# A change to a kernel

A Trainium2 kernel in raw Bass. Each change is traced through the code before it is run; then its result is given, and at the end why.

## The inputs

The reference program's inputs, by name, type and shape:

~~~text
L0_attn_x: float32 [8, 512, 128]
L0_attn_ln1_g: float32 [128]
L0_attn_ln1_b: float32 [128]
L0_attn_Wq: float32 [128, 1024]
L0_attn_Wk: float32 [128, 1024]
L0_attn_Wv: float32 [128, 1024]
L0_attn_Wo: float32 [1024, 128]
L0_attn_ln2_g: float32 [128]
L0_attn_ln2_b: float32 [128]
L0_attn_Wf1: float32 [128, 512]
L0_attn_Wf2: float32 [512, 128]
L0_ffn_gate_w: float32 [128, 8]
L0_ffn_gate_b: float32 [8]
L0_ffn_w1: float32 [8, 128, 512]
L0_ffn_b1: float32 [8, 512]
L0_ffn_w2: float32 [8, 512, 128]
L0_ffn_b2: float32 [8, 128]
~~~

## The kernel

This version passes the check below. Parts that the changes do not touch are left out, as marked.

~~~python
from contextlib import ExitStack
import concourse.bass as bass
from concourse import mybir
F32 = mybir.dt.float32
F32R = mybir.dt.float32r
BF16 = mybir.dt.bfloat16
U32 = mybir.dt.uint32
I32 = mybir.dt.int32
ALU = mybir.AluOpType
ACT = mybir.ActivationFunctionType
AX = mybir.AxisListType
P = 128
B, T, D = 8, 512, 128
CH = T // P
H, DH = 16, 64
PAIRS = H // 2
DV1 = DH + 1
NF = 4
F = NF * P
E = 8
TOKENS = B * T
EPS_LN = 1e-5
EPS_DEN = 1e-6
REGION = TOKENS + P
# ... lines 25 to 34 left out
def build(nc, x_d, ln1_g, ln1_b, wq_d, wk_d, wv_d, wo_d, ln2_g, ln2_b, wf1_d, wf2_d,
# ... lines 36 to 39 left out
    with ExitStack() as ctx:
        def sb(name, shape, dt=F32):
            return ctx.enter_context(nc.sbuf_tensor(name, shape, dt))
        def sem(name):
            return ctx.enter_context(nc.semaphore(name))
        wq = [sb(f"wq_{k}", [P, H * DH], F32R) for k in ("hi", "lo")]
        wk = [sb(f"wk_{k}", [P, H * DH], F32R) for k in ("hi", "lo")]
        wv = [sb(f"wv_{k}", [P, H * DH], F32R) for k in ("hi", "lo")]
        wo = [sb(f"wo_{k}", [P, PAIRS * D], F32R) for k in ("hi", "lo")]
# ... lines 49 to 57 left out
        before = sb("before", [P, P], BF16)
        ones_b = sb("ones_b", [P, P], BF16)
        cols = sb("cols", [P, 4])
        neg_half = sb("neg_half", [P, CH])
        iota_e = sb("iota_e", [P, E])
        gw = sb("gw", [P, E])
        gb = sb("gb", [P, E])
        v_aug = sb("v_aug", [P, CH * H * DV1])
        va = v_aug[:, :].rearrange("p (c h j) -> p c h j", c=CH, h=H)
        hT = [[sb(f"hT{n}_{k}", [P, T], F32R) for k in ("hi", "lo")] for n in range(2)]
# ... lines 68 to 74 stand in the diff
        def take(n, back=None):
            if back is not None:
                spot[0] = back
            a = spot[0]
# ... lines 79 to 82 left out
        qT = [take(T) for _ in range(2)]
        kT = [take(T) for _ in range(2)]
        ktok = chunks(take(T))
        am = [chunks(take(T)) for _ in range(2)]
        on = chunks(take(T))
        e_q, e_k = take(T), take(T)
        xln = chunks(take(T))
        xres = chunks(take(T))
        h32 = take(T)
        g32 = [take(T) for _ in range(2)]
        behind = spot[0]
        x1 = chunks(take(T))
        xx1 = chunks(take(T))
        colT = take(T)
# ... lines 97 to 102 left out
        yb = [take(D) for _ in range(2)]
        yw = [take(D) for _ in range(RING)]
        x3_all = take(B * T)
        xc = x3_all.rearrange("p (b c d) -> p b c d", b=B, c=CH)
        zs = [chunks(take(T)) for _ in range(2)]
        assert spot[0] <= WORK * T
        z = [v_aug[:, n * 2 * T:(n + 1) * 2 * T].rearrange("p (c k d) -> p c k d", c=CH, k=2) for n in range(2)]
        sc = [chunks(v_aug[:, n * T:(n + 1) * T]) for n in (4, 5)]
        oc = [chunks(v_aug[:, n * T:(n + 1) * T]) for n in (6, 7)]
# ... lines 112 to 116 left out
        den = sb("den", [P, 4])
        rden = sb("rden", [P, 4])
        lg = sb("lg", [P, CH, E])
        lmax = sb("lmax", [P, CH])
        pe_ = sb("gate_exp", [P, CH, E])
        top = sb("top", [P, CH, 8])
        topi = sb("topi", [P, CH, 8], U32)
# ... lines 124 to 130 stand in the diff
        slot = sb("slot", [P, 2, CH], U32)
        dest = sb("dest", [P, CH, 2])
        cnt = sb("cnt", [P, E])
        nt = sb("nt", [P, E])
# ... lines 135 to 142 left out
        padi = sb("padi", [P, E], U32)
        pcol = sb("pcol", [P, 1])
# ... lines 145 to 147 left out
        bank = [ctx.enter_context(nc.psum_tensor(f"bank{n}", [P, 512], F32)) for n in range(8)]
        bkA, bkB, bkC, bkE, bkF, bkG, bkH, bkY = bank
        ld_stage = [sem(f"ld_stage{n}") for n in range(2)]
        ld_w, ld_small, ld_b1, ld_w2, ld_b2 = (sem(n) for n in ("ld_w", "ld_small", "ld_b1", "ld_w2", "ld_b2"))
        ld_xln, ld_xres = sem("ld_xln"), sem("ld_xres")
        cst, cst_dve, whi, wlo, w1hi, w1lo = (sem(n) for n in ("cst", "cst_dve", "whi", "wlo", "w1hi", "w1lo"))
        q_mm, k_mm, v_mm, sc_mm, kt_mm, u_mm, o_mm, ot_mm, wo_mm = (
            sem(n) for n in ("q_mm", "k_mm", "v_mm", "sc_mm", "kt_mm", "u_mm", "o_mm", "ot_mm", "wo_mm"))
        q_relu, q_exp, k_relu, k_exp, v_sb, kt_sb, ot_hi, yT_sb = (
            sem(n) for n in ("q_relu", "q_exp", "k_relu", "k_exp", "v_sb", "kt_sb", "ot_hi", "yT_sb"))
        q_phi, k_phi, a_msk, s_part, s_sb, o_den, o_sb, ot_lo = (
            sem(n) for n in ("q_phi", "k_phi", "a_msk", "s_part", "s_sb", "o_den", "o_sb", "ot_lo"))
        ln_st, ln_mv, ln_ve, ln_r, ln_x = ([sem(f"{a}{n}") for n in range(3)]
                                           for a in ("ln_st", "ln_mv", "ln_ve", "ln_r", "ln_x"))
        f1_mm, yt_mm, h2_mm, ff1_mm, ff2_mm, y2_mm, x3_mm, gate_mm, rank_mm = (
            sem(n) for n in ("f1_mm", "yt_mm", "h2_mm", "ff1_mm", "ff2_mm", "y2_mm", "x3_mm", "gate_mm", "rank_mm"))
# ... lines 164 to 171 stand in the diff
        res_st = [sem(f"res_st{n}") for n in range(RING)]
        xt_mm, l1_mm, ht_mm, l2_mm, xt_hi, xt_lo, hb_sb, ht_a, ht_v, yb_sb, yw_sb = (
            sem(n) for n in ("xt_mm", "l1_mm", "ht_mm", "l2_mm", "xt_hi", "xt_lo", "hb_sb", "ht_a", "ht_v", "yb_sb",
                             "yw_sb"))
        ld_x3 = sem("ld_x3")
        ld_z = [sem(f"ld_z{n}") for n in range(2)]
        z_sum, c_sb, c_st, c_mv, c_ve, c_r, c_nb, c_out = (
            sem(n) for n in ("z_sum", "c_sb", "c_st", "c_mv", "c_ve", "c_r", "c_nb", "c_out"))
        out_st = [sem(f"out_st{n}") for n in range(2)]
        def x_of(b):
            return x_d[bass.ds(b, 1), :, :].rearrange("o (c p) d -> p (o c) d", p=P)
# ... lines 183 to 189 stand in the diff
        @block.sync
        def _(sp):
            sp.dma_start(xln, x_of(0)).then_inc(ld_xln, 16)
            sp.dma_start(cols[:, 0:1], ln1_g.rearrange("(p o) -> p o", o=1)).then_inc(ld_small, 16)
# ... lines 194 to 197 left out
            sp.dma_start(v_aug[:, 3072:4096].rearrange("p (t n) -> p t n", t=PAIRS),
                         wo_d.rearrange("(t p) n -> p t n", p=P)).then_inc(ld_w, 16)
            sp.dma_start(stage[:, 0, :], wf1_d).then_inc(ld_stage[0], 16)
            sp.dma_start(stage[:, 1, :].rearrange("p (t n) -> p t n", t=NF),
# ... lines 202 to 209 left out
            sp.dma_start(w2[:, :].rearrange("p (e t n) -> p e t n", e=E, t=NF),
# ... lines 211 to 226 left out
            def store_x3(b):
                sp.wait_ge(ln_x[2], b + 1)
                sp.dma_start(x3_d[bass.ds(b * T, T), :].rearrange("(c p) d -> p c d", p=P),
                             routed[:, :, 0, 0:D]).then_inc(x3_st, 16)
# ... lines 231 to 245 left out
            sp.wait_ge(sct, 16 * 2 * CH * B)
# ... lines 247 to 255 left out
            sp.wait_ge(x3_st, 16 * B)
# ... lines 257 to 281 left out
            for n in range(2):
                sp.wait_ge(out_st[n], 16 * (B // 2))
        @block.tensor
        def _(pe):
# ... lines 286 to 289 left out
            def blk(c, n=P):
                return slice(c * n, (c + 1) * n)
            ALLT = slice(0, T)
            def turn(out, src):
                for c in range(CH):
                    mm = pe.transpose(out[:, blk(c)], src(c), ident[:, :])
                return mm
            def q_proj(par, p):
                split3(bkA[:, :], wq, blk(p), hT[par], ALLT).then_inc(q_mm, 1)
            def k_proj(par, p):
                split3(bkB[:, :], wk, blk(p), hT[par], ALLT).then_inc(k_mm, 1)
            def v_proj(par, half, c):
# ... lines 302 to 304 left out
                pe.matmul(out, h[0][:, blk(c)], wv[1][:, blk(half, 512)], start=False, stop=True).then_inc(v_mm, 1)
            def front_t(b):
                pe.wait_ge(ln_x[0], b + 1)
                turn(bkE, lambda c: xln[:, c, :]).then_inc(f1_mm, 1)
            def otr():
                turn(bkC, lambda c: on[:, c, :]).then_inc(ot_mm, 1)
            def wo_acc(p):
                split3(bkY[:, :], wo, blk(p), oT, ALLT, first=(p == 0), last=(p == PAIRS - 1)).then_inc(wo_mm, 1)
            def y_t(b, out):
                pe.wait_ge(yT_sb, b + 1)
                turn(out, lambda c: colT[:, blk(c)]).then_inc(yt_mm, 1)
# ... lines 316 to 318 left out
            def ffn1(b, f, out):
                if f == 0:
                    pe.wait_ge(h2_lo, b + 1)
                split3(out[:, :], wf1, blk(f), h2T, ALLT).then_inc(ff1_mm, 1)
            def ffn2(b, out):
                for f in range(NF):
                    pe.wait_ge(g_lo, b * NF + f + 1)
                    g = [gT[0][:, f, :], gT[1][:, f, :]]
                    mm = split3(out[:, :], wf2, blk(f), g, ALLT, first=(f == 0), last=(f == NF - 1))
                mm.then_inc(ff2_mm, 1)
            def y2_t(b, out):
                pe.wait_ge(y2_sb, b + 1)
                turn(out, lambda c: colT[:, blk(c)]).then_inc(y2_mm, 1)
            def x3_t(b, out):
                pe.wait_ge(ln_x[2], b + 1)
                turn(out, lambda c: routed[:, c, 0, 0:D]).then_inc(x3_mm, 1)
            def gate(b, out):
                pe.wait_ge(x3T_sb, b + 1)
                for c in range(CH):
                    mm = pe.matmul(out[:, blk(c, E)], colT[:, blk(c)], gw[:, :], start=True, stop=True)
                mm.then_inc(gate_mm, 1)
# ... lines 340 to 347 stand in the diff
                begin = first and p == 0
                nxt = not (last and p == PAIRS - 1)
                npar = par if p < PAIRS - 1 else 1 - par
                pe.wait_ge(q_phi, g + 1)
                pe.wait_ge(k_phi, g + 1)
# ... lines 353 to 361 stand in the diff
                    hs = slice(h * DH, (h + 1) * DH)
                    for c in range(CH):
                        mm = pe.matmul((bkE, bkF)[h][:, blk(c)], kT[cur][hs, blk(c)], qT[cur][hs, blk(c)],
                                       start=True, stop=True)
# ... lines 366 to 374 stand in the diff
                for c in range(CH - 1):
                    for h in range(2):
                        hs = slice(h * DH, (h + 1) * DH)
# ... lines 378 to 392 stand in the diff
                    front_t(b + 1)
                if not first:
                    if p == 1:
# ... lines 396 to 412 stand in the diff
                if not begin:
                    pe.wait_ge(ot_lo, g)
                    if p == 1 and not first:
                        pe.wait_ge(yT_sb, b)
                    wo_acc((p - 1) % PAIRS)
# ... lines 418 to 427 stand in the diff
                    v_proj(par, 1, p)
# ... lines 429 to 434 stand in the diff
            pe.wait_ge(cst, CST_ALL)
            front_t(0)
            pe.wait_ge(h_lo, 1)
            pe.wait_ge(wlo, 4)
            q_proj(0, 0)
            k_proj(0, 0)
# ... lines 441 to 445 left out
            with pe.Fori(1, B - 2, 2) as b:
                sequence(b, 1, False, False)
                sequence(b + 1, 0, False, False)
            sequence(B - 1, 1, False, True)
            b = B - 1
            pe.wait_ge(o_sb, 2 * B * PAIRS)
# ... lines 452 to 457 stand in the diff
            ffn1(b, 1, bkB)
            ffn1(b, 2, bkG)
            ffn1(b, 3, bkH)
            ffn2(b, bkC)
            y2_t(b, bkY)
            x3_t(b, bkA)
            gate(b, bkB)
# ... lines 465 to 468 left out
            X, L, M, Y = bank[0:2], bank[2:4], bank[4:6], bank[6:8]
            def expert(t):
                return pe.value_load(tile_e[0:1, bass.ds(t, 1)], min_val=0, max_val=E - 1)
            def rows_t(t0, n, reuse):
# ... lines 473 to 477 left out
                pe.transpose(X[n % 2][:, 0:P], xg[n][:, 0:D], ident[:, :]).then_inc(xt_mm, 1)
# ... lines 479 to 486 left out
            def hidden_t(t, n, reuse):
# ... lines 488 to 490 left out
                for f in range(NF):
                    mm = pe.transpose(M[n % 2][:, blk(f)], hb[n % 2][:, blk(f)], ident[:, :])
                mm.then_inc(ht_mm, 1)
            def layer2(t, n, e, reuse):
# ... lines 495 to 497 left out
                for f in range(NF):
                    mm = pe.matmul(Y[n % 2][:, 0:D], hTe[n % 2][:, blk(f)], w2[:, bass.ds(e * F + f * D, D)],
                                   start=(f == 0), stop=(f == NF - 1))
                mm.then_inc(l2_mm, 1)
# ... lines 502 to 519 left out
        def _(act):
            def copy(out, src):
                return act.activation(out, src, ACT.Copy)
            def y_copy(b):
                act.wait_ge(wo_mm, PAIRS * (b + 1))
                copy(colT, bkY[:, :]).then_inc(yT_sb, 1)
            def h2_copy(b):
                act.wait_ge(h232_sb, b + 1)
                copy(h2T[0][:, :], h32).then_inc(h2_hi, 1)
            def gelus(b, fs, banks):
                for f in fs:
                    if f >= 2:
                        act.wait_ge(g_lo, b * NF + f - 1)
                    act.wait_ge(ff1_mm, b * NF + f + 1)
                    act.activation(g32[f % 2], banks[f][:, :], ACT.Gelu).then_inc(gelu_sb, 1)
            def y2_copy(b, src):
                act.wait_ge(ff2_mm, b + 1)
                copy(colT, src[:, :]).then_inc(y2_sb, 1)
            def x3_copy(b, src):
                act.wait_ge(x3_mm, b + 1)
                copy(colT, src[:, :]).then_inc(x3T_sb, 1)
            def gate_exp(b):
                act.wait_ge(lg_st, 2 * (b + 1))
                act.activation(pe_[:, :, :], lg[:, :, :], ACT.Exp).then_inc(ex_sb, 1)
# ... lines 544 to 546 left out
            def q_exps(g):
                act.wait_ge(q_mm, g + 1)
                act.activation(e_q, bkA[:, :], ACT.Relu, scale=-1.0).then_inc(q_relu, 1)
                act.wait_ge(q_relu, g + 1)
                act.activation(e_q, e_q, ACT.Exp, scale=-1.0).then_inc(q_exp, 1)
            def k_exps(g):
                act.wait_ge(k_mm, g + 1)
                act.activation(e_k, bkB[:, :], ACT.Relu, scale=-1.0).then_inc(k_relu, 1)
                act.wait_ge(k_relu, g + 1)
                act.activation(e_k, e_k, ACT.Exp, scale=-1.0).then_inc(k_exp, 1)
            def v_copy(n, half, c):
                act.wait_ge(v_mm, n)
                copy(va[:, c, half * 8:(half + 1) * 8, 0:DH],
                     bkC[:, :].rearrange("p (h j) -> p h j", h=8)).then_inc(v_sb, 1)
            def step(b, par, p, first, last):
                g = b * PAIRS + p
# ... lines 563 to 566 left out
                if not (last and p == PAIRS - 1):
                    act.wait_ge(q_phi, g + 1)
                    q_exps(g + 1)
                    act.wait_ge(k_phi, g + 1)
# ... lines 571 to 574 left out
                    act.wait_ge(h32_sb, b + 2)
                    copy(hT[1 - par][0][:, :], h32).then_inc(h_hi, 1)
                if not first:
                    if p == 0:
# ... lines 579 to 596 stand in the diff
            def sequence(b, par, first, last):
                for p in range(PAIRS):
                    step(b, par, p, first, last)
            act.wait_ge(ld_w, 64)
# ... lines 601 to 614 left out
            with act.Fori(1, B - 2, 2) as b:
                sequence(b, 1, False, False)
                sequence(b + 1, 0, False, False)
            sequence(B - 1, 1, False, True)
# ... lines 619 to 626 left out
            X, M = bank[0:2], bank[4:6]
            HALF = F // 2
            def rows_hi(t, n, reuse):
# ... lines 630 to 632 left out
                copy(xT[n % 2][0][:, :], X[n % 2][:, 0:P]).then_inc(xt_hi, 1)
# ... lines 634 to 638 left out
            def weigh(t, n):
                act.wait_ge(yb_sb, t + 1)
                act.activation(yw[n], yb[n % 2], ACT.Copy, scale=xg[n][:, D + 1:D + 2]).then_inc(yw_sb, 1)
# ... lines 642 to 667 left out
        def _(dve):
# ... lines 669 to 672 left out
            def ln_stats(k, src, i):
                for c in range(CH):
                    ins = dve.bn_stats(stats[k][:, c, :], src[:, c, :])
                ins.then_inc(ln_st[k], 1)
                apart(dve)
                dve.wait_ge(ln_st[k], i + 1)
                for c in range(CH):
                    ins = dve.bn_aggr(mv[k][:, c, :], stats[k][:, c, :])
                ins.then_inc(ln_mv[k], 1)
            def ln_apply(k, out, src, i):
                dve.wait_ge(ln_r[k], i + 1)
                for c in range(CH):
                    ins = dve.tensor_scalar(out(c), src[:, c, :], mv[k][:, c, 0:1], rstd[k][:, c:c + 1],
                                            ALU.subtract, ALU.mult)
                ins.then_inc(ln_x[k], 1)
# ... lines 688 to 694 left out
            def front_scale(b, reuse):
# ... lines 696 to 698 left out
                dve.tensor_scalar(h32, bkE[:, :], cols[:, 0:1], cols[:, 1:2], ALU.mult, ALU.add).then_inc(h32_sb, 1)
# ... lines 700 to 703 left out
            def residual1(b, src):
                dve.wait_ge(yt_mm, b + 1)
                dve.wait_ge(ld_xres, 16 * (b + 1))
                dve.tensor_tensor(x1, bank_chunks(src), xres, ALU.add).then_inc(x1_sb, 1)
                dve.wait_ge(x1_sb, b + 1)
                dve.tensor_tensor(xx1, x1, xres, ALU.add).then_inc(xx_sb, 1)
                ln_stats(1, x1, b)
            def norm2(b):
                dve.wait_ge(xx_sb, b + 1)
                ln_apply(1, lambda c: x1[:, c, :], x1, b)
            def scale2(b, src, fronts):
                dve.wait_ge(h2_mm, b + 1)
                dve.wait_ge(h_lo, fronts)
                dve.tensor_scalar(h32, src[:, :], cols[:, 2:3], cols[:, 3:4], ALU.mult, ALU.add).then_inc(h232_sb, 1)
            def low2(b):
                dve.wait_ge(h2_hi, b + 1)
                dve.wait_ge(h232_sb, b + 1)
                low(h2T[1][:, :], h32, h2T[0][:, :]).then_inc(h2_lo, 1)
            def split_g(b, fs):
                for f in fs:
                    dve.wait_ge(gelu_sb, b * NF + f + 1)
                    dve.tensor_copy(gT[0][:, f, :], g32[f % 2]).then_inc(g_hi, 1)
                for f in fs:
                    dve.wait_ge(g_hi, b * NF + f + 1)
                    low(gT[1][:, f, :], g32[f % 2], gT[0][:, f, :]).then_inc(g_lo, 1)
            def residual2(b, src):
                dve.wait_ge(y2_mm, b + 1)
                dve.tensor_tensor(xx1, bank_chunks(src), xx1, ALU.add).then_inc(s3_sb, 1)
                dve.wait_ge(s3_sb, b + 1)
                ln_stats(2, xx1, b)
            def norm3(b):
                ln_apply(2, lambda c: routed[:, c, 0, 0:D], xx1, b)
            def logits(b, src):
                dve.wait_ge(gate_mm, b + 1)
# ... lines 738 to 744 stand in the diff
                                  ALU.subtract).then_inc(lg_st, 1)
            def top2(b):
                apart(dve)
                dve.wait_ge(ex_sb, b + 1)
                for c in range(CH):
                    ins = dve.max(top[:, c, :], pe_[:, c, :])
                ins.then_inc(tp, 1)
                apart(dve)
                dve.wait_ge(tp, TP_STEPS * b + 1)
                for c in range(CH):
                    ins = dve.max_index(topi[:, c, :], top[:, c, :], pe_[:, c, :])
                dve.tensor_tensor(wsum[:, :], top[:, :, 0], top[:, :, 1], ALU.add).then_inc(tp, 1)
                dve.wait_ge(tp, TP_STEPS * b + 2)
                dve.reciprocal(wsum[:, :], wsum[:, :])
                for k in range(2):
                    ins = dve.tensor_tensor(onehot[:, k, :, :],
                                            topi[:, :, k:k + 1].broadcast_to([P, CH, E]),
                                            iota_e[:, :].unsqueeze(1).broadcast_to([P, CH, E]), ALU.is_equal)
                ins.then_inc(tp, 1)
                dve.wait_ge(tp, TP_STEPS * b + 3)
                dve.tensor_tensor(routed[:, :, :, D + 1], top[:, :, 0:2],
                                  wsum[:, :].unsqueeze(2).broadcast_to([P, CH, 2]), ALU.mult)
# ... lines 767 to 788 stand in the diff
            def q_phis(g, gp):
                dve.wait_ge(q_exp, g + 1)
                phi(qT[gp], bkA, e_q).then_inc(q_phi, 1)
            def k_phis(g, gp):
                dve.wait_ge(k_exp, g + 1)
                phi(kT[gp], bkB, e_k).then_inc(k_phi, 1)
# ... lines 795 to 797 left out
            def normalise(g, bk, half):
                dve.wait_ge(o_mm, 2 * g + half + 1)
                o4 = bk[:, 0:4 * DV1].rearrange("p (x j) -> p x j", x=4)
                i = 4 * g + 2 * half
                dve.tensor_scalar(den[:, :], o4[:, :, DH], EPS_DEN, None, ALU.max).then_inc(o_den, 1)
                dve.wait_ge(o_den, i + 1)
                dve.reciprocal(rden[:, :], den[:, :]).then_inc(o_den, 1)
                dve.wait_ge(o_den, i + 2)
                dve.tensor_tensor(on[:, 2 * half:2 * half + 2, :].rearrange("p c (h j) -> p (c h) j", h=2),
                                  o4[:, :, 0:DH], rden[:, :].unsqueeze(2).broadcast_to([P, 4, DH]),
                                  ALU.mult).then_inc(o_sb, 1)
# ... lines 809 to 821 stand in the diff
                ins.then_inc(s_sb, 1)
            def step(b, par, p, first, last):
                g = b * PAIRS + p
                nxt = not (last and p == PAIRS - 1)
                for h in range(2):
                    dve.wait_ge(sc_mm, 2 * g + h + 1)
# ... lines 828 to 846 stand in the diff
                    front_scale(b + 1, True)
# ... lines 848 to 862 stand in the diff
                if p == 1 and not last:
                    front_apply(b + 1)
# ... lines 865 to 872 stand in the diff
                    dve.wait_ge(w1hi, p + 1)
                    low(w1[1][:, p * F:(p + 1) * F], stage[:, p % 2, :], w1[0][:, p * F:(p + 1) * F]).then_inc(w1lo, 1)
# ... lines 875 to 883 stand in the diff
            front_scale(0, False)
            for n, w in enumerate((wq, wk)):
                dve.wait_ge(whi, n + 1)
                low(w[1][:, :], v_aug[:, n * 1024:(n + 1) * 1024], w[0][:, :]).then_inc(wlo, 1)
# ... lines 888 to 892 left out
            dve.memset(va[:, :, :, DH:DV1], 1.0).then_inc(cst_dve, 1)
            for n, w in enumerate((wf1, wf2)):
                dve.wait_ge(whi, n + 5)
                low(w[1][:, :], stage[:, n, :], w[0][:, :]).then_inc(wlo, 1)
# ... lines 897 to 903 stand in the diff
            with dve.Fori(1, B - 2, 2) as b:
                sequence(b, 1, False, False)
                sequence(b + 1, 0, False, False)
            sequence(B - 1, 1, False, True)
            b = B - 1
            ot_low(B * PAIRS)
            residual1(b, bkF)
            norm2(b)
            scale2(b, bkE, B)
            low2(b)
            split_g(b, (0, 1))
            split_g(b, (2, 3))
            residual2(b, bkY)
            norm3(b)
            logits(b, bkB)
            top2(b)
            place(b, bkG)
            n = [0]
            def then(ins):
                n[0] += 1
# ... lines 924 to 930 stand in the diff
            then(dve.tensor_reduce(nt[:, :], gt32[:, :, :], AX.X, ALU.add))
            then(dve.tensor_tensor_scan(ntc[:, :], one_e[:, :], nt[:, :], 0.0, ALU.mult, ALU.add))
            then(dve.tensor_tensor(le[:, :, :], ntc[:, :].unsqueeze(1).broadcast_to(EB),
                                   tidx[:, :].unsqueeze(2).broadcast_to(EB), ALU.is_le))
            then(dve.tensor_reduce(en[:, :], le[:, :, :], AX.X, ALU.add))
            then(dve.tensor_tensor(le[:, :, :], le[:, :, :], nt[:, :].unsqueeze(1).broadcast_to(EB), ALU.mult))
            then(dve.tensor_reduce(cx[:, :], le[:, :, :], AX.X, ALU.add))
            then(dve.tensor_tensor(cx[:, :], tidx[:, :], cx[:, :], ALU.subtract))
            then(dve.tensor_scalar(cx[:, :], cx[:, :], float(P), None, ALU.mult))
            dve.scalar_tensor_tensor(out=tile_r[:, :], in0=en[:, :], scalar=float(REGION), in1=cx[:, :],
# ... lines 941 to 947 stand in the diff
                return dve.value_load(tile_e[0:1, bass.ds(t, 1)], min_val=0, max_val=E - 1)
            def rows_lo(t, k):
                dve.wait_ge(xt_hi, t + 1)
                low(xT[k % 2][1][:, :], X[k % 2][:, 0:P], xT[k % 2][0][:, :]).then_inc(xt_lo, 1)
            def bias1(t, k, e, reuse):
# ... lines 953 to 955 left out
                dve.tensor_tensor(hb[k % 2], L[k % 2][:, :], b1_rows[:, bass.ds(e * F, F)], ALU.add).then_inc(hb_sb, 1)
            def bias2(t, k, e, reuse):
# ... lines 958 to 960 left out
                dve.tensor_tensor(yb[k % 2], Y[k % 2][:, 0:D], b2_rows[:, bass.ds(e * D, D)], ALU.add
# ... lines 962 to 980 left out
            def group(i, k, reuse):
# ... lines 982 to 985 left out
                dve.tensor_tensor(sc[k], x3_of, zs[k], ALU.add).then_inc(c_sb, 1)
                dve.wait_ge(c_sb, i + 1)
                for c in range(CH):
                    ins = dve.bn_stats(stats[k][:, c, :], sc[k][:, c, :])
                ins.then_inc(c_st, 1)
                apart(dve)
                dve.wait_ge(c_st, i + 1)
                for c in range(CH):
                    ins = dve.bn_aggr(mv[k][:, c, :], stats[k][:, c, :])
                ins.then_inc(c_mv, 1)
            def bias_of(i, k):
                dve.wait_ge(c_r, i + 1)
                dve.scalar_tensor_tensor(out=nmr[k][:, :], in0=mv[k][:, :, 0], scalar=-1.0, in1=rs_c[k][:, :], op0=ALU.mult,
                                         op1=ALU.mult).then_inc(c_nb, 1)
# ... lines 1000 to 1004 left out
            with dve.Fori(2, B - 1, 2) as i:
# ... lines 1006 to 1010 left out
        def _(pool):
            def count(v):
                return v if isinstance(v, int) else pool.snap(pool.to_reg(v))
            def rstds(k, i):
                nth = count(i + 1)
                apart(pool)
                pool.wait_ge(ln_mv[k], nth)
                pool.tensor_scalar(ve[k][:, :], mv[k][:, :, 1], EPS_LN, 1.0, ALU.add, ALU.mult).then_inc(ln_ve[k], 1)
                apart(pool)
# ... lines 1020 to 1031 stand in the diff
                    for k in range(2):
                        pool.indirect_dma_start(rows_d, bass.IndirectOffsetOnAxis(slot[:, k, c:c + 1], 0),
                                                routed[:, c, k, :], None).then_inc(sct, 16)
                pool.wait_ge(sct, count(2 * CH * 16 * (b + 1)))
# ... lines 1036 to 1038 left out
            def then(ins, wait=True):
                n[0] += 1
                ins.then_inc(cst, 1)
                if wait:
                    pool.wait_ge(cst, n[0])
            then(pool.memset(ident[:, :], 0.0))
            then(pool.affine_select(out=ident[:, :], in_=ident[:, :], compare_op=ALU.not_equal, fill=1.0, base=0,
                                    pattern=[[-1, P]], channel_multiplier=1), False)
            then(pool.memset(causal[:, :], 1.0))
            then(pool.affine_select(out=causal[:, :], in_=causal[:, :], compare_op=ALU.is_ge, fill=0.0, base=0,
                                    pattern=[[1, P]], channel_multiplier=-1), False)
            then(pool.memset(ones_b[:, :], 1.0))
            then(pool.affine_select(out=before[:, :], in_=ones_b[:, :], compare_op=ALU.is_gt, fill=0.0, base=0,
# ... lines 1052 to 1078 left out
            def store(t, k):
                nth = count(t + 1)
                apart(pool)
                pool.wait_ge(yw_sb, nth)
# ... lines 1083 to 1087 left out
            def group(i0, k, reuse):
# ... lines 1089 to 1092 left out
                pool.tensor_tensor(zs[k], z[k][:, :, 0, :], z[k][:, :, 1, :], ALU.add).then_inc(z_sum, 1)
            def rs(i, k):
                nth = count(i + 1)
                apart(pool)
                pool.wait_ge(c_mv, nth)
                pool.tensor_scalar(ve[k][:, :], mv[k][:, :, 1], EPS_LN, 1.0, ALU.add, ALU.mult).then_inc(c_ve, 1)
                pool.wait_ge(c_ve, nth)
# ... lines 1100 to 1126 left out
~~~

## The check

Each version is built for the chip and then run in the instruction-level simulator with its race detector on. The run must end, and the outputs must be finite and agree with the reference within bounds. A version can fail by a data race, a semaphore race, a deadlock, NaN or inf, wrong values, a read of memory that it has not written, or a refusal by the build. The simulator fills memory that was never written with NaN and refuses most reads of bytes that still belong to an earlier tile.

## Change 1, to the kernel above

~~~diff
--- before.py
+++ after.py
@@ -68,7 +68,7 @@
         h2T = [sb(f"h2T_{k}", [P, T], F32R) for k in ("hi", "lo")]
         gT = [sb(f"gT_{k}", [P, NF, T], F32R) for k in ("hi", "lo")]
         oT = [sb(f"oT_{k}", [P, T], F32R) for k in ("hi", "lo")]
-        state = sb("state", [P, CH - 1, 2 * DV1])
+        state = sb("state", [P, CH - 1, DV1])
         routed = sb("routed", [P, CH, 2, ROW])
         work = sb("work", [P, WORK * T])
         spot = [0]
@@ -124,7 +124,7 @@
         wsum = sb("wsum", [P, CH])
         onehot = sb("onehot", [P, 2, CH, E])
         chosen = sb("chosen", [P, CH, E], BF16)
-        base = sb("base", [P, CH + 1, E])
+        base = sb("base", [P, E])
         rank = sb("rank", [P, CH, E])
         prod = sb("prod", [P, 2, CH, E])
         slot_f = sb("slot_f", [P, 2, CH])
@@ -164,8 +164,8 @@
         h32_sb, h_hi, h_lo, x1_sb, xx_sb, h232_sb, h2_hi, h2_lo, gelu_sb, g_hi, g_lo = (
             sem(n) for n in ("h32_sb", "h_hi", "h_lo", "x1_sb", "xx_sb", "h232_sb", "h2_hi", "h2_lo", "gelu_sb",
                              "g_hi", "g_lo"))
-        y2_sb, s3_sb, x3T_sb, lg_sb, lg_st, ex_sb, tp, rk, rt_sb, dup_sb, x3_st, sct = (
-            sem(n) for n in ("y2_sb", "s3_sb", "x3T_sb", "lg_sb", "lg_st", "ex_sb", "tp", "rk", "rt_sb", "dup_sb",
+        y2_sb, s3_sb, x3T_sb, lg_sb, lg_st, ex_sb, tp, rk, cnt_sb, rt_sb, dup_sb, x3_st, sct = (
+            sem(n) for n in ("y2_sb", "s3_sb", "x3T_sb", "lg_sb", "lg_st", "ex_sb", "tp", "rk", "cnt_sb", "rt_sb", "dup_sb",
                              "x3_st", "sct"))
         plan, nh_set, pads_dmy, dmy_st, pad_st = (sem(n) for n in ("plan", "nh_set", "pads_dmy", "dmy_st", "pad_st"))
         ld_xg = [sem(f"ld_xg{n}") for n in range(RING)]
@@ -183,7 +183,7 @@
         CST_ALL = 15
         PLAN_DONE = 14
         TP_STEPS = 4
-        RK_STEPS = CH + 7
+        RK_STEPS = 5
         def apart(eng):
             eng.wait_ge(nh_set, 1)
         block = ctx.enter_context(nc.Block())
@@ -340,8 +340,14 @@
             def ranks(b, out):
                 pe.wait_ge(tp, (b + 1) * TP_STEPS)
                 flat = chosen[:, :, :].rearrange("p c e -> p (c e)")
-                pe.matmul(out[:, 0:CH * E], before[:, :], flat, start=True, stop=True)
-                pe.matmul(out[:, CH * E:2 * CH * E], ones_b[:, :], flat, start=True, stop=True).then_inc(rank_mm, 1)
+                pe.matmul(out[:, 0:CH * E], before[:, :], flat, start=True, stop=False)
+                for c in range(1, CH):
+                    pe.matmul(out[:, c * E:CH * E], ones_b[:, :], flat[:, 0:(CH - c) * E], start=False,
+                              stop=(c == CH - 1))
+                for c in range(CH):
+                    mm = pe.matmul(out[:, CH * E:(CH + 1) * E], ones_b[:, :], chosen[:, c, :], start=(c == 0),
+                                   stop=(c == CH - 1))
+                mm.then_inc(rank_mm, 1)
             def step(b, par, p, first, last):
                 g = b * PAIRS + p
                 cur = p % 2
@@ -353,9 +359,8 @@
                 if p == 3 and not last:
                     pe.wait_ge(h32_sb, b + 2)
                 if not first:
-                    done = {0: [(lg_sb, b), (rt_sb, b)], 2: [(x1_sb, b)], 3: [(h232_sb, b)],
-                            4: [(gelu_sb, b * NF - 2)], 5: [(gelu_sb, b * NF)], 6: [(y2_sb, b), (s3_sb, b)],
-                            7: [(x3T_sb, b)]}
+                    done = {0: [(cnt_sb, b)], 2: [(x1_sb, b)], 3: [(h232_sb, b)], 4: [(gelu_sb, b * NF - 2)],
+                            5: [(y2_sb, b)], 6: [(s3_sb, b)], 7: [(x3T_sb, b), (lg_sb, b)]}
                     for what, count in done.get(p, []):
                         pe.wait_ge(what, count)
                 for h in range(2):
@@ -366,9 +371,10 @@
                     mm.then_inc(sc_mm, 1)
                 pe.wait_ge(v_sb, 2 * CH * B if last and p > CH else CH + g)
                 turn(bkC, lambda c: kT[cur][:, blk(c)]).then_inc(kt_mm, 1)
+                if p == 4 and not first:
+                    pe.wait_ge(gelu_sb, b * NF)
                 if nxt:
                     q_proj(npar, (p + 1) % PAIRS)
-                    k_proj(npar, (p + 1) % PAIRS)
                 pe.wait_ge(a_msk, 2 * g + 2)
                 pe.wait_ge(kt_sb, g + 1)
                 pe.wait_ge(v_sb, 2 * CH * b + (CH if p < PAIRS // 2 else 2 * CH))
@@ -378,15 +384,19 @@
                         mm = pe.matmul(bkF[hs, blk(c, DV1)], ktok[:, c, hs],
                                        va[:, c, 2 * p + h, :], start=True, stop=True)
                 mm.then_inc(u_mm, 1)
+                if nxt:
+                    k_proj(npar, (p + 1) % PAIRS)
                 if not begin:
                     pe.wait_ge(o_sb, 2 * g)
                     otr()
                 def outputs(c, out):
-                    if c > 0:
-                        pe.matmul(out[:, 0:2 * DV1], qT[cur][:, blk(c)], state[:, c - 1, :], start=True, stop=False)
                     for h in range(2):
+                        hs = slice(h * DH, (h + 1) * DH)
+                        if c > 0:
+                            pe.matmul(out[:, blk(h, DV1)], qT[cur][hs, blk(c)], state[hs, c - 1, :], start=True,
+                                      stop=False)
                         mm = pe.matmul(out[:, blk(h, DV1)], am[h][:, c, :], va[:, c, 2 * p + h, :],
-                                       start=(c == 0), stop=(c == 0 or h == 1))
+                                       start=(c == 0), stop=True)
                     return mm
                 outputs(0, bkG[:, 0:130])
                 if p == 2 and not last:
@@ -396,17 +406,13 @@
                         y_t(b - 1, bkE)
                     if p == 3:
                         ffn1(b - 1, 0, bkE)
-                    if p == 4:
-                        ffn1(b - 1, 2, bkE)
                     if p == 5:
-                        ffn2(b - 1, bkE)
-                    if p == 7:
-                        gate(b - 1, bkE)
+                        y2_t(b - 1, bkE)
+                    if p == 6:
+                        x3_t(b - 1, bkE)
                 pe.wait_ge(s_sb, g + 1)
                 if not first and p == 3:
                     ffn1(b - 1, 1, bkF)
-                if not first and p == 4:
-                    ffn1(b - 1, 3, bkF)
                 outputs(1, bkG[:, 130:260]).then_inc(o_mm, 1)
                 outputs(2, bkH[:, 0:130])
                 outputs(3, bkH[:, 130:260]).then_inc(o_mm, 1)
@@ -418,10 +424,10 @@
                 if not first:
                     if p == 2:
                         h2_t(b - 1, bkF)
-                    if p == 5:
-                        y2_t(b - 1, bkF)
+                    if p == 4:
+                        ffn2(b - 1, bkF)
                     if p == 6:
-                        x3_t(b - 1, bkF)
+                        gate(b - 1, bkF)
                     if p == 7:
                         ranks(b - 1, bkF)
                 if p < CH:
@@ -429,6 +435,11 @@
                 elif not last:
                     pe.wait_ge(h_lo, b + 2)
                     v_proj(1 - par, 0, p - CH)
+                if p == 3 and not first:
+                    pe.wait_ge(q_phi, g + 2)
+                    ffn1(b - 1, 2, bkA)
+                    pe.wait_ge(k_phi, g + 2)
+                    ffn1(b - 1, 3, bkB)
             def sequence(b, par, first, last):
                 for p in range(PAIRS):
                     step(b, par, p, first, last)
@@ -452,6 +463,7 @@
             otr()
             pe.wait_ge(ot_lo, B * PAIRS)
             wo_acc(PAIRS - 1)
+            pe.wait_ge(cnt_sb, B)
             y_t(b, bkF)
             h2_t(b, bkE)
             ffn1(b, 0, bkA)
@@ -579,18 +591,19 @@
                         y_copy(b - 1)
                     if p == 3:
                         gelus(b - 1, (0, 1), {0: bkE, 1: bkF})
-                    if p == 4:
-                        gelus(b - 1, (2, 3), {2: bkE, 3: bkF})
-                    if p == 5:
-                        y2_copy(b - 1, bkE)
-                    if p == 7:
-                        gate_exp(b - 1)
+                    if p == 6:
+                        x3_copy(b - 1, bkE)
                 if p < CH:
                     v_copy(g + CH + 1, 1, p)
                 elif not last:
                     v_copy(g + CH + 1, 0, p - CH)
-                if p == 6 and not first:
-                    x3_copy(b - 1, bkF)
+                if not first:
+                    if p == 3:
+                        gelus(b - 1, (2, 3), {2: bkA, 3: bkB})
+                    if p == 4:
+                        y2_copy(b - 1, bkF)
+                    if p == 6:
+                        gate_exp(b - 1)
                 if last:
                     act.wait_ge(ld_stage[p % 2], 16 * (p // 2 + 2))
                     copy(w1[0][:, p * F:(p + 1) * F], stage[:, p % 2, :]).then_inc(w1hi, 1)
@@ -738,7 +751,7 @@
                 dve.tensor_tensor(lg[:, :, :], src[:, 0:CH * E].rearrange("p (c e) -> p c e", c=CH),
                                   gb[:, :].unsqueeze(1).broadcast_to([P, CH, E]), ALU.add
                                   ).then_inc(lg_sb, 1)
-                dve.wait_ge(lg_sb, b + 2)
+                dve.wait_ge(lg_sb, b + 1)
                 dve.tensor_reduce(lmax[:, :], lg[:, :, :], AX.X, ALU.max).then_inc(lg_st, 1)
                 dve.wait_ge(lg_st, 2 * b + 1)
                 dve.tensor_tensor(lg[:, :, :], lg[:, :, :], lmax[:, :].unsqueeze(2).broadcast_to([P, CH, E]),
@@ -767,22 +780,18 @@
                 dve.tensor_tensor(chosen[:, :, :], onehot[:, 0, :, :], onehot[:, 1, :, :], ALU.add).then_inc(tp, 1)
             def place(b, src):
                 dve.wait_ge(rank_mm, b + 1)
-                n = [b * RK_STEPS]
-                def then(ins):
-                    n[0] = n[0] + 1
-                    ins.then_inc(rk, 1)
-                    dve.wait_ge(rk, n[0])
-                tot = src[:, CH * E:2 * CH * E].rearrange("p (c e) -> p c e", c=CH)
-                then(dve.tensor_copy(base[:, 0, :], base[:, CH, :]))
-                for c in range(CH):
-                    then(dve.tensor_tensor(base[:, c + 1, :], tot[:, c, :], base[:, c, :], ALU.add))
-                then(dve.tensor_tensor(rank[:, :, :], src[:, 0:CH * E].rearrange("p (c e) -> p c e", c=CH),
-                                       base[:, 0:CH, :], ALU.add))
-                for k in range(2):
-                    then(dve.tensor_tensor(prod[:, k, :, :], rank[:, :, :], onehot[:, k, :, :], ALU.mult))
-                then(dve.tensor_copy(routed[:, :, :, D].bitcast(U32), dest[:, :, :]))
-                then(dve.tensor_scalar(dest[:, :, :], dest[:, :, :], float(2 * T), None, ALU.add))
-                then(dve.tensor_reduce(slot_f[:, :, :], prod[:, :, :, :], AX.X, ALU.add))
+                dve.tensor_tensor(rank[:, :, :], src[:, 0:CH * E].rearrange("p (c e) -> p c e", c=CH),
+                                  base[:, :].unsqueeze(1).broadcast_to([P, CH, E]), ALU.add).then_inc(rk, 1)
+                dve.tensor_copy(routed[:, :, :, D].bitcast(U32), dest[:, :, :]).then_inc(rk, 1)
+                dve.wait_ge(rk, RK_STEPS * b + 1)
+                dve.tensor_tensor(base[:, :], src[:, CH * E:(CH + 1) * E], base[:, :], ALU.add).then_inc(cnt_sb, 1)
+                dve.tensor_tensor(prod[:, :, :, :], onehot[:, :, :, :],
+                                  rank[:, :, :].unsqueeze(1).broadcast_to([P, 2, CH, E]), ALU.mult).then_inc(rk, 1)
+                dve.wait_ge(rk, RK_STEPS * b + 2)
+                dve.tensor_scalar(dest[:, :, :], dest[:, :, :], float(2 * T), None, ALU.add).then_inc(rk, 1)
+                dve.wait_ge(rk, RK_STEPS * b + 3)
+                dve.tensor_reduce(slot_f[:, :, :], prod[:, :, :, :], AX.X, ALU.add).then_inc(rk, 1)
+                dve.wait_ge(rk, RK_STEPS * b + 5)
                 dve.tensor_copy(slot[:, :, :], slot_f[:, :, :]).then_inc(rt_sb, 1)
             def phi(out, pre, e):
                 return dve.scalar_tensor_tensor(out=out, in0=pre[:, :], scalar=0.0, in1=e, op0=ALU.max, op1=ALU.add)
@@ -809,13 +818,11 @@
             def states(g):
                 dve.wait_ge(u_mm, g + 1)
                 for c in range(CH - 1):
-                    for h in range(2):
-                        hs, js = slice(h * DH, (h + 1) * DH), slice(h * DV1, (h + 1) * DV1)
-                        u = bkF[hs, c * DV1:(c + 1) * DV1]
-                        if c == 0:
-                            ins = dve.tensor_copy(state[hs, 0, js], u)
-                        else:
-                            ins = dve.tensor_tensor(state[hs, c, js], u, state[hs, c - 1, js], ALU.add)
+                    u = bkF[:, c * DV1:(c + 1) * DV1]
+                    if c == 0:
+                        ins = dve.tensor_copy(state[:, 0, :], u)
+                    else:
+                        ins = dve.tensor_tensor(state[:, c, :], u, state[:, c - 1, :], ALU.add)
                     if c < CH - 2:
                         ins.then_inc(s_part, 1)
                         dve.wait_ge(s_part, 2 * g + c + 1)
@@ -828,19 +835,19 @@
                     dve.tensor_tensor(am[h], bank_chunks((bkE, bkF)[h]),
                                       causal[:, :].unsqueeze(1).broadcast_to([P, CH, P]), ALU.mult).then_inc(a_msk, 1)
                 if not first:
-                    if p == 2:
-                        norm2(b - 1)
                     if p == 3:
                         low2(b - 1)
-                    if p == 4:
-                        split_g(b - 1, (0, 1))
-                    if p == 5:
-                        split_g(b - 1, (2, 3))
+                    if p == 6:
+                        norm3(b - 1)
+                states(g)
                 if nxt:
                     q_phis(g + 1, (p + 1) % 2)
-                states(g)
+                if p == 7 and not first:
+                    top2(b - 1)
                 if nxt:
                     k_phis(g + 1, (p + 1) % 2)
+                if p == 4 and not first:
+                    split_g(b - 1, (2, 3))
                 if not (first and p == 0):
                     ot_low(g)
                 if p == 2 and not last:
@@ -848,15 +855,13 @@
                 if not first:
                     if p == 1:
                         residual1(b - 1, bkE)
-                    if p == 6:
-                        norm3(b - 1)
-                    if p == 7:
-                        logits(b - 1, bkE)
+                    if p == 2:
+                        norm2(b - 1)
+                    if p == 5:
+                        residual2(b - 1, bkE)
                 normalise(g, bkG, 0)
                 if p == 2 and not last:
                     front_low(b + 1, 1 - par)
-                if p == 7 and not first:
-                    top2(b - 1)
                 normalise(g, bkH, 1)
                 if p == 0 and not last:
                     front_stats(b + 1)
@@ -865,8 +870,10 @@
                 if not first:
                     if p == 2:
                         scale2(b - 1, bkF, B if last else b + 2)
-                    if p == 5:
-                        residual2(b - 1, bkF)
+                    if p == 3:
+                        split_g(b - 1, (0, 1))
+                    if p == 6:
+                        logits(b - 1, bkF)
                     if p == 7:
                         place(b - 1, bkF)
                 if last:
@@ -875,9 +882,8 @@
             def sequence(b, par, first, last):
                 for p in range(PAIRS):
                     step(b, par, p, first, last)
-            dve.memset(state[:, :, :], 0.0).then_inc(lg_sb, 1)
             dve.memset(neg_half[:, :], -0.5).then_inc(nh_set, 1)
-            dve.memset(den[:, :], 1.0).then_inc(rt_sb, 1)
+            dve.memset(den[:, :], 1.0).then_inc(cnt_sb, 1)
             front_stats(0)
             front_apply(0)
             dve.wait_ge(ld_small, 16 * 6)
@@ -897,7 +903,7 @@
             q_phis(0, 0)
             k_phis(0, 0)
             dve.wait_ge(cst, CST_ALL)
-            dve.tensor_scalar(base[:, CH, :], iota_e[:, :], float(REGION), None, ALU.mult)
+            dve.tensor_scalar(base[:, :], iota_e[:, :], float(REGION), None, ALU.mult)
             dve.tensor_copy(pads[:, :, D].bitcast(U32), padf[:, E:2 * E]).then_inc(pads_dmy, 1)
             dve.wait_ge(dmy_st, 32)
             sequence(0, 0, True, False)
@@ -924,7 +930,7 @@
                 ins.then_inc(plan, 1)
                 dve.wait_ge(plan, n[0])
             EB = [P, TILES + AHEAD, E]
-            then(dve.scalar_tensor_tensor(out=cnt[:, :], in0=iota_e[:, :], scalar=-float(REGION), in1=base[:, CH, :],
+            then(dve.scalar_tensor_tensor(out=cnt[:, :], in0=iota_e[:, :], scalar=-float(REGION), in1=base[:, :],
                                           op0=ALU.mult, op1=ALU.add))
             then(dve.tensor_tensor(gt32[:, :, :], cnt[:, :].unsqueeze(2).broadcast_to([P, E, 32]),
                                    m32[:, :].unsqueeze(1).broadcast_to([P, E, 32]), ALU.is_gt))
@@ -941,7 +947,7 @@
                                      op0=ALU.mult, op1=ALU.add)
             then(dve.memset(pads[:, :, :], 0.0))
             then(dve.tensor_copy(pads[:, :, D].bitcast(U32), padf[:, 0:E]))
-            then(dve.tensor_scalar(padi[:, :], base[:, CH, :], pcol[:, 0:1], None, ALU.add))
+            then(dve.tensor_scalar(padi[:, :], base[:, :], pcol[:, 0:1], None, ALU.add))
             then(dve.tensor_scalar(tile_e[:, :], en[:, :], float(E - 1), None, ALU.min))
             X, L, M, Y = bank[0:2], bank[2:4], bank[4:6], bank[6:8]
             def expert(t):
@@ -1020,12 +1026,12 @@
                 pool.wait_ge(ln_ve[k], nth)
                 pool.tensor_tensor(rstd[k][:, :], ve[k][:, :], neg_half[:, :], ALU.pow).then_inc(ln_r[k], 1)
             def scatter(b):
-                nth, placed, stored = count(b + 1), count(b + 2), count(16 * (b + 1))
+                nth, stored = count(b + 1), count(16 * (b + 1))
                 apart(pool)
                 pool.wait_ge(ln_x[2], nth)
                 pool.tensor_copy(routed[:, :, 1, 0:D], routed[:, :, 0, 0:D]).then_inc(dup_sb, 1)
                 apart(pool)
-                pool.wait_ge(rt_sb, placed)
+                pool.wait_ge(rt_sb, nth)
                 pool.wait_ge(dup_sb, nth)
                 pool.wait_ge(x3_st, stored)
                 for c in range(CH):
~~~

### Trace

**Step 1. The hunks in order.**
- `state` shrinks to `[P, 3, 65]`; `base` becomes `[P, E]`; `cnt_sb` is added; `RK_STEPS = 5`.
- `ranks`: two accumulation groups in one bank, columns 0:32 and 32:40.
- PE `done` table rewritten; a `gelu_sb` wait comes before `q_proj` at p=4; `k_proj` moves behind the `u` matmuls.
- `outputs`: one state matmul per head, on partitions `hs`, into bkG and bkH.
- PE moves: `y2_t` p=5 bkE, `x3_t` p=6 bkE, `ffn2` p=4 bkF, `gate` p=6 bkF, `ffn1` 2 and 3 at the end of p=3 into bkA and bkB; tail waits on `cnt_sb`.
- ACT: `x3_copy`, `gelus (2,3)`, `y2_copy` and `gate_exp` follow those moves.
- DVE: `logits` waits `b + 1`; `place` rewritten; `states` on 128 partitions; step reordered; `state` memset removed; `den` memset increments `cnt_sb`; `base` uses renamed.
- Pool: `scatter` waits `rt_sb >= b + 1`.

**Step 2. `outputs`, flags and bits.** For c=1 the order is: state h0 into bkG[130:195] with start, `am` h0 adding, state h1 into bkG[195:260] with start, `am` h1 adding. Does the second start spoil h0? The Trainium skill, "PSUM — Partial Sum Buffer", states that a start clears bits and not data. Group h0 has ended by then, so its sums stay. Shapes: lhsT `[64,128]` and rhs `[64,65]` both start at partition 0 or both at 64. `state` is written in full by `states` and read after `s_sb >= g+1`, so the removed memset is not needed.

**Step 3. `outputs`, row tiles.** The state matmuls now contract over 64 partitions: h0 uses array rows 0–63, h1 rows 64–127. The old one used all 128. The issue order into bkH is A (rows 0–63, columns 0:65), B (full, 0:65), C (rows 64–127, 65:130), D (full), then the same for c=3. All write partitions 0–127 of one bank. Is there a semaphore between A and C? None: the first increment is `o_mm` after the last matmul, and no wait lies between. The same page states that different row tiles may not access one bank at once, that software must synchronise them, and that two such writes of one tiling mode in one bank and quadrant raise the collision error. The old code kept apart exactly this case: the score matmuls go to `(bkE, bkF)[h]`, and the `u` matmuls go to disjoint partitions `bkF[hs, ...]`. The full-array matmul B stands between A and C. "TensorE: Matmul & The Clock Gate" states that matmuls start and end in program order; it does not say that B holds C back until A has finished. The pair A and C is therefore ordered by queue position alone. It first arises at g=0, c=1, in bkG, on every schedule.

**Step 4. `ranks`.** The first matmul starts on columns 0:32. Shift c adds the totals of chunk j to chunk j+c, which gives the prefix sum over chunks. The second group starts at 32:40 after the first has stopped, and sums four chunks. Both fit one bank; operands are bf16.

**Step 5. Counts.** `lg_sb` lost its initial increment, so `logits(b)` brings it to b+1, which matches its wait. PE at p=7 of sequence b waits for b, reached by `logits(b-1)`. `rt_sb` likewise reaches b+1 at `place(b)`. `cnt_sb` starts at 1, and `place(j)` makes it j+2. At p=0 of b, bkF was last read by `place(b-2)`, which gives b. In the tail, `place(6)` gives 8 = B. `rk` gets five increments per call: rank, dest copy, prod, dest add, reduce. The waits 5b+1, +2, +3, +5 each name the right producer. The `rank` read of bkF precedes the `base` update through `rk >= 5b+1`, so `cnt_sb` covers both bank reads.

**Step 6. bkA and bkB at p=3 and 4 (b=1, g=11).** PE waits `q_phi >= 13`, given by DVE `q_phis(12)` in step 11, which followed `q_exp`; bkA has no reader left. `ffn1` f=2 writes it, and bkB follows after `k_phi >= 13`. ACT `gelus(0,(2,3))` waits `g_lo >= 1, 2`, from `split_g(0,(0,1))` at the end of DVE p=3, which needs only `gelu_sb` 1 and 2. At p=4 PE waits `gelu_sb >= 4` before `q_proj` and `k_proj`. ACT's gelus need nothing from PE p=4, so no cycle forms. `done[4]`, `gelu_sb >= 2`, frees bkE and bkF for the scores.

**Step 7. bkE and bkF, p=4 to 7.**
- p=4: `ffn2` into bkF waits `g_lo` up to 4, from `split_g(2,3)`, and follows `s_sb`. `y2_copy` reads bkF; `done[5]` waits `y2_sb`.
- p=5: `y2_t` into bkE after `a_msk`; `residual2` reads it; `done[6]` waits `s3_sb`.
- p=6: DVE runs `norm3` before `states`. PE issues `x3_t` after the `u` matmuls, waiting `ln_x[2]`, so `states` is not starved. `rstds(2)` on Pool needs only `ln_mv[2]` from p=5. `gate` into bkF waits `x3T_sb`; `done[7]` waits both `x3T_sb` and `lg_sb`.
- `colT`: `x3_copy` follows `x3_mm`, after `norm3`, after `y2_mm`, so `y2_t` has finished reading.
- p=7: `top2` waits `ex_sb`; `gate_exp` at ACT p=6 waits `lg_st` from the end of DVE p=6. `ranks` waits `tp`.

**Step 8. DVE order against the moved `k_proj`.** DVE runs masks, `states`, `q_phis`, `k_phis`, `ot_low`, `normalise`. PE issues `k_proj` right after `u_mm`, before any wait on `o_sb` or `s_sb`. ACT's `k_exps(g+1)` needs `k_mm`; lines 563–566 and 571–574 of ACT are left out, and the `kt_sb` copy's position among them is not printed. If it came after `k_exps`, PE would wait `kt_sb` before `k_proj` and hang; the printed lines do not settle it.

**Step 9. `routed` reuse.** `norm3(b-1)` now precedes `q_phis` at p=6. The Pool waits `sct` for `scatter(b-2)` before `rstds(2, b-1)` if its loop keeps that order, and `ln_apply` waits `ln_r[2]`; the loop is left out. `norm2` still waits `xx_sb` and `ln_r[1]`, and comes before `scale2`, while `h2_t` follows `outputs(1)`.

**Step 10. Weighing.** Counts, bits and bank hand-overs close on printed waits. The fault that stands on every schedule is step 3: writes from row tiles 0–63 and 64–127 into bkG, then bkH, with no semaphore, first met at g=0. The intervening full-array matmul leaves some chance that the detector treats them as ordered. The hang of step 8 rests on unseen lines and ranks below. The forecast is a PSUM bank conflict reported as a data race.

Verdict before the run: it fails with a data race (chance of passing: 35 in 100).

### Result

The version failed with a data race.

~~~text
PsumBankConflict: PSUM bank conflict (core 0): PE WRITE(bank5) and the earlier PE WRITE(bank5) both use PSUM bank 5, partitions 0-31, and nothing orders them: the earlier instruction is PE instruction #49 and engine PE is only synchronized with PE instructions through #43. PSUM collision: two Tensor Engine matmuls from different row tiles (stationary operands at SBUF partitions 0 and 64, tiling mode 64x128) write the same PSUM bank quadrant (partitions 0-127 and 0-127) without ordering. The PE array runs different row tiles of one tiling mode concurrently; on trn2 this is NRT error 1004 (PSUM_COLLISION) at 4 or more fp32 columns per matmul and silently wrong sums at 1-2 columns.
Prior Instruction I-691 :  PE Matmult wait:S[s_sb]>=1 out=[dt.float32@bank5_set+130:[[512, 128], [1, 65]]] in=[dt.float32@state_set:[[195, 64], [1, 65]], dt.float32@work_set+128:[[9728, 64], [1, 128]]] start_tensor_calc=True stop_tensor_calc=False tile_size=(64, 128) tile_position=(0, 0) 
Current Instruction I-693 :  PE Matmult out=[dt.float32@bank5_set+195:[[512, 128], [1, 65]]] in=[dt.float32@state_set+12480:[[195, 64], [1, 65]], dt.float32@work_set+622720:[[9728, 64], [1, 128]]] start_tensor_calc=True stop_tensor_calc=False tile_size=(64, 128) tile_position=(64, 0) 
~~~

## Trying a fix

Step 3 found this. The message's I-691 and I-693 are the c=1 state matmuls of heads 0 and 1 at g=0: row tiles 0 and 64, both into bank5 (bkG), at columns 130 and 195. One bank per head keeps the two row tiles apart.

~~~diff
--- before.py
+++ after.py
@@ -390,14 +390,12 @@
                     pe.wait_ge(o_sb, 2 * g)
                     otr()
-                def outputs(c, out):
-                    for h in range(2):
-                        hs = slice(h * DH, (h + 1) * DH)
-                        if c > 0:
-                            pe.matmul(out[:, blk(h, DV1)], qT[cur][hs, blk(c)], state[hs, c - 1, :], start=True,
-                                      stop=False)
-                        mm = pe.matmul(out[:, blk(h, DV1)], am[h][:, c, :], va[:, c, 2 * p + h, :],
-                                       start=(c == 0), stop=True)
-                    return mm
-                outputs(0, bkG[:, 0:130])
+                def outputs(c, h):
+                    hs = slice(h * DH, (h + 1) * DH)
+                    out = (bkG, bkH)[h][:, blk(c, DV1)]
+                    if c > 0:
+                        pe.matmul(out, qT[cur][hs, blk(c)], state[hs, c - 1, :], start=True, stop=False)
+                    return pe.matmul(out, am[h][:, c, :], va[:, c, 2 * p + h, :], start=(c == 0), stop=True)
+                for h in range(2):
+                    outputs(0, h)
                 if p == 2 and not last:
                     front_t(b + 1)
@@ -414,7 +412,8 @@
                 if not first and p == 3:
                     ffn1(b - 1, 1, bkF)
-                outputs(1, bkG[:, 130:260]).then_inc(o_mm, 1)
-                outputs(2, bkH[:, 0:130])
-                outputs(3, bkH[:, 130:260]).then_inc(o_mm, 1)
+                for h in range(2):
+                    for c in range(1, CH):
+                        mm = outputs(c, h)
+                    mm.then_inc(o_mm, 1)
                 if not begin:
                     pe.wait_ge(ot_lo, g)
@@ -813,5 +812,5 @@
                 dve.reciprocal(rden[:, :], den[:, :]).then_inc(o_den, 1)
                 dve.wait_ge(o_den, i + 2)
-                dve.tensor_tensor(on[:, 2 * half:2 * half + 2, :].rearrange("p c (h j) -> p (c h) j", h=2),
+                dve.tensor_tensor(on[:, :, half * DH:(half + 1) * DH],
                                   o4[:, :, 0:DH], rden[:, :].unsqueeze(2).broadcast_to([P, 4, DH]),
                                   ALU.mult).then_inc(o_sb, 1)
~~~

bkG now receives only row tile 0 and full-array matmuls, bkH only row tile 64 and full-array ones. Both are free at chunk 0, since PE has waited o_sb >= 2g; o_mm still gets two increments, each after its bank's last write. normalise reads four chunks of one head and writes that head's columns of on, so shapes agree. The remaining risk is a second fault in the reordered steps or left-out lines; passing is more likely than not. Chance of passing: 77 in 100.

The patched version passed the check.

The pass confirms that one bank per head removes the row-tile conflict and that no second fault lay behind it in the check; it was not run on a chip. The patch cures the fault and keeps the narrow `state`. The first `o_mm` now follows all four chunks of head 0, not chunks 0 and 1 of both heads. "PE has waited o_sb >= 2g" is false at g=0, where `if not begin:` skips that wait.

## Why change 1 failed

The rule, in the message and in the Trainium skill, "PSUM — Partial Sum Buffer", alike: different row tiles of one tiling mode writing one bank and quadrant must be synchronised by software, whatever their columns. Before the change, `outputs` used one state matmul per chunk after the first, over all 128 partitions, `qT[cur][:, blk(c)]`, so it held no row tiles.

On a chip that page gives error 1004 from 4 columns up for such a pair, and these matmuls have 65; the page does not say whether the full-array matmul between them prevents it.

The trace in hindsight. The forecast was right. Step 3 decided it, with the right cause, bank (`bkG`) and trip (g=0, c=1).

One claim in step 3 is false: "kept apart exactly this case" covers the score matmuls only. The `u` matmuls use `ktok[:, c, hs]` on all 128 partitions; they are column tiles, not row tiles. The counts of steps 5 and 6 (`cnt_sb` 8, `q_phi` 13, `g_lo` 1 and 2) recount correctly.

The doubt of step 10 is settled for the checker: the matmul between the pair does not order it. Steps 8 and 9 rested on left-out lines; the patched version keeps the moved `k_proj` and `norm3`, and neither the hang nor a `routed` race appeared in its run.

To carry over. When a change splits a contraction into matmuls on different row tiles (here operands that start at partitions 0 and 64), check whether their outputs share a PSUM bank and quadrant. Disjoint columns and queue order do not separate two of them of one tiling mode; a different bank or quadrant for each, or a semaphore wait between them, does.
